# A change to a kernel

A Trainium2 kernel in raw Bass. Each change is traced through the code before it is run; then its result is given, and at the end why.

## The inputs

The reference program's inputs, by name, type and shape:

~~~text
x: float32 [2, 1024, 256]
ctx_1024: float32 [2, 64, 256]
mask_Bx1xSxS2_bk1: bool [2, 1, 1024, 64]
L0_attn_WQ: float32 [16, 16, 256]
L0_attn_WK: float32 [16, 16, 256]
L0_attn_WV: float32 [16, 16, 256]
L0_attn_WO: float32 [16, 256, 16]
L0_xattn_Wq: float32 [256, 256]
L0_xattn_bq: float32 [256]
L0_xattn_Wk: float32 [256, 256]
L0_xattn_bk: float32 [256]
L0_xattn_Wv: float32 [256, 256]
L0_xattn_bv: float32 [256]
L0_xattn_Wo: float32 [256, 256]
L0_xattn_bo: float32 [256]
L0_ffn_input_ids: int32 [2, 128]
L0_ffn_gate_w: float32 [16, 256]
L0_ffn_gate_b: float32 [16]
L0_ffn_w13: float32 [16, 256, 256]
L0_ffn_w2: float32 [16, 256, 128]
L0_ffn_w13_s: float32 [256, 256]
L0_ffn_w2_s: float32 [256, 128]
~~~

## The kernel

This version passes the check below. Parts that the changes do not touch are left out, as marked.

~~~python
from contextlib import ExitStack
import concourse.bass as bass
from concourse import mybir
F32 = mybir.dt.float32
F32R = mybir.dt.float32r
BF16 = mybir.dt.bfloat16
U8 = mybir.dt.uint8
I32 = mybir.dt.int32
U32 = mybir.dt.uint32
ALU = mybir.AluOpType
ACT = mybir.ActivationFunctionType
AX = mybir.AxisListType
P = 128
B, S, D, H, DH = 2, 1024, 256, 16, 16
KC = D // P
T = B * S
NT = T // P
TB = S // P
S2 = 64
E, TOPK, INTER = 16, 4, 128
XR = D + E + TOPK + 1
REGION = T + P
# ... lines 23 to 28 stand in the diff
SCALE = DH ** -0.5
NEG = -1e30
MASKED = -4e15
HG = 4
NG = B * H // HG
GB = H // HG
VW = DH + 1
HS = 32
SPLIT_Q = (0, 1, 2, 0, 1, 0)
SPLIT_K = (0, 0, 0, 1, 1, 2)
KR = len(SPLIT_Q) * DH
# ... lines 40 to 52 stand in the diff
        _w = min(CH, P * (_i + 1) - CH * _c)
        if _w > 0:
            _n = min(HG, CH // _w)
            A_JOBS += [(_i, _c, _w, _h, _n) for _h in range(0, HG, _n)]
NA = len(A_JOBS)
B_JOBS = [(c, j, pr) for c in range(NC) for j in range((c + 1) * CH // P) for pr in range(2)]
# ... lines 59 to 93 left out
def vector_order(g):
# ... lines 95 to 97 left out
    m = out.index(("M", 0))
    early = [s for s in out[:m] if s[0] == "A2"]
# ... lines 100 to 107 stand in the diff
    for step in range(2 * NT + LAGS["I"]):
        for kind, lag in LAGS.items():
# ... lines 110 to 123 left out
        for kind, after, c in SHARED_STEPS:
# ... lines 125 to 130 left out
        for kind, b in (("U", s + 2), ("T", s + 4), ("H", s + 1), ("D", s)):
# ... lines 132 to 134 left out
def build(nc, a, out, qk_parts, l_dram, slots, sums_of, marks):
    with ExitStack() as ctx:
        def sb(name, shape, dt):
            return ctx.enter_context(nc.sbuf_tensor(name, shape, dt))
        def sem(name):
            return ctx.enter_context(nc.semaphore(name))
        def wait(eng, s, value):
            if not isinstance(value, int) or value > 0:
                eng.wait_ge(s, value)
# ... lines 144 to 149 left out
        xT = sb("x_T", [P, KC, T], F32)
# ... lines 151 to 157 left out
        ks = stacks[:, 14336:20480].bitcast(BF16).rearrange("p (u h s) -> p u h s", u=3, h=HG)
        vg_flat = vg[:].rearrange("p u t h v -> p (u t h v)")
# ... lines 160 to 166 stand in the diff
        temps = sb("temps", [P, 6144], F32)
# ... lines 168 to 173 left out
        on_mem = sb("o_norm", [P, NG * S], F32)
# ... lines 175 to 182 left out
        sg = ct[:, 0:1024].rearrange("p (u s) -> p u s", u=2)
# ... lines 184 to 196 stand in the diff
        w_mem = sb("w_o1_xqkv", [P, 2048], F32)
        wo1 = w_mem[:, 0:512].rearrange("p (c n) -> p c n", c=GB // 2)
        wxq, wxk, wxv = (w_mem[:, 512 * i:512 * i + 512].rearrange("p (c n) -> p c n", c=KC) for i in (1, 2, 3))
        used = [0]
# ... lines 201 to 206 stand in the diff
        bk = sb("b_k", [P, 2], F32)
        gw = sb("gate_w", [P, KC, E], F32)
# ... lines 209 to 211 left out
        identf = sb("ident_f", [P, P], F32)
# ... lines 213 to 229 left out
        biased_mem = over_w(NT * (E + TOPK))
# ... lines 231 to 235 left out
        comb = over_w(NT * E).rearrange("p (t e) -> p t e", t=NT)
        mpick = over_w(NT * E // 2).bitcast(BF16).rearrange("p (t e) -> p t e", t=NT)
        msum = over_w(NGR * E // 2).bitcast(BF16).rearrange("p (q e) -> p q e", q=NGR)
        mtile = over_w(E)
        vrow = over_w(GMAX * E).rearrange("p (t e) -> p t e", t=GMAX)
        rtop = over_w(NT * 8).rearrange("p (t e) -> p t e", t=NT)
        ridx = over_w(NT * TOPK).bitcast(I32).rearrange("p (t k) -> p t k", t=NT)
# ... lines 243 to 251 stand in the diff
        assert used[0] <= 2048
        brow = onehot[:, E:E + 1]
# ... lines 254 to 260 stand in the diff
        earlier = causA
        assert stacks_at == vg_at + 4 * 3072 and temps_at == stacks_at + 4 * 20480
# ... lines 263 to 266 left out
        s13s = nc.alloc_sbuf_tensor_at("s13_split", [P, 2, KC * 2 * INTER], F32R, offset=temps_at + 4 * 4096)
# ... lines 268 to 271 left out
        xs_h = nc.alloc_sbuf_tensor_at("x_high", [P, KC, T], F32R, offset=on_at)
        xs_l = nc.alloc_sbuf_tensor_at("x_low", [P, KC, T], F32R, offset=xT_at)
# ... lines 274 to 278 left out
        ps = ctx.enter_context(nc.psum_tensor("ps", [P, 8, CH], F32))
# ... lines 280 to 294 left out
        l_spread = [sem(f"l_spread{u}") for u in range(2)]
        b_ready, b_exp, pv_done, o_kept, l_moved, l_recip, o_done, vg_ready = (
            sem(n) for n in ("b_ready", "b_exp", "pv_done", "o_kept", "l_moved", "l_recip", "o_done", "vg_ready"))
        y_ready, ln_in, ln_chain, ln_pow, ln_done, xT_ready, xT_kept = (
            sem(n) for n in ("y_ready", "ln_in", "ln_chain", "ln_pow", "ln_done", "xT_ready", "xT_kept"))
        kv_ready, kv_kept, mask_ready, xq_ready, xq_kept = (
            sem(n) for n in ("kv_ready", "kv_kept", "mask_ready", "xq_ready", "xq_kept"))
        xs_ready, xs_max, xs_sub, xp_exp, xpT_ready, xpT_kept, xo_recip, xo_norm, xoT_ready = (
# ... lines 303 to 309 stand in the diff
        scattered = [sem(f"scattered{q}") for q in range(NGR)]
        tab_out, tab_in, rows_in, padded = (sem(n) for n in ("tab_out", "tab_in", "rows_in", "padded"))
        ln_shift = sem("ln_shift")
        w_hi, w_lo, xs_hi, xs_lo, h_hi, h_lo = (sem(n) for n in ("w_hi", "w_lo", "xs_hi", "xs_lo", "h_hi", "h_lo"))
        g_ready, g_silu, h_done, moe_y, y_added = (
            sem(n) for n in ("g_ready", "g_silu", "h_done", "moe_y", "y_added"))
        xb_in = [sem(f"block_in{u}") for u in range(XB)]
        xb_T, xb_hi, xb_lo, gu_ready, gu_silu, hb_done, hb_T, hb_hi, hb_lo, yb_ready, c_ready = (
# ... lines 318 to 324 stand in the diff
        V_BANKS = (6, 7, 6, 7, 6, 2, 3, 4)
        QK = [(b, o, t) for b in range(B) for o in range(2) for t in range(2)]
# ... lines 327 to 339 left out
        P1_DVE += [_tail[2]] + _tail[:2] + _tail[3:]
# ... lines 341 to 347 stand in the diff
            return (1, b // 4 + 1) if b % 4 == 3 else (0, b + 1 - (b + 1) // 4)
        KV_TILES = (5, 15)
# ... lines 350 to 358 left out
        def _(sp):
# ... lines 360 to 434 left out
            for i in range(4):
                some = slice(4 * i, 4 * i + 4)
                sp.dma_start(w13r[:, some, 1], a["w13"][:, some]).then_inc(ld_we[i], 16)
                sp.dma_start(w2r[:, some, 1], a["w2"][:, some]).then_inc(ld_we[i], 16)
            sp.dma_start(consts, a["consts"]).then_inc(ld_const, 16)
# ... lines 440 to 443 left out
            sp.wait_ge(o_scaled, NG)
# ... lines 445 to 469 stand in the diff
                if b % XB4 == 0:
                    upto = min(b + XB4, NBK)
                    _, four = nc.values_load_multi_w_load_instructions(
                        tabrow[1:2, b:upto], engines=[mybir.EngineType.SP], min_val=0, max_val=ROWS - P,
# ... lines 474 to 481 stand in the diff
                                 sums_of[0:TOPK * T].rearrange("(k p j) d -> p k j d", k=TOPK, p=P)
# ... lines 483 to 488 left out
        def _(pool):
# ... lines 490 to 549 left out
            def w_low(e):
                pool.wait_ge(w_hi, 2 * e + 2)
                for raw, high, low in zip(raw_of(e), part_of(e, 0), part_of(e, 1)):
# ... lines 553 to 559 stand in the diff
                power(t)
# ... lines 561 to 565 left out
            for kind, n in XO:
# ... lines 567 to 577 left out
                if kind == "C":
                    q, t, k = n
                    if (t, k) == (FIRST[q], 0):
                        pool.wait_ge(r_index, q + 1)
                        pool.wait_ge(r_comb, q + 1)
                        pool.wait_ge(ln_done, NT + FIRST[q + 1])
                    pool.indirect_dma_start(
                        slots, bass.IndirectOffsetOnAxis(ridx[:, t, k:k + 1].bitcast(U32), 0),
                        xe[:, t, :], None).then_inc(scattered[q], 16)
            for b in range(NBK):
# ... lines 588 to 594 stand in the diff
                act.wait_ge(qk_ready, n + 1)
# ... lines 596 to 598 left out
                nc.scalar.activation(parts[:, n % 2, 0, :], src, ACT.Copy).then_inc(part_a, 1)
# ... lines 600 to 650 left out
            def shared(c):
                act.wait_ge(g_ready, c + 1)
                wait(act, h_done, c - 1)
                nc.scalar.activation(sg[:, c % 2, :], ps[:, c % 2, :], ACT.Silu).then_inc(g_silu, 1)
                act.wait_ge(h_done, c + 1)
                wait(act, moe_y, c - 1)
                if c == 0:
                    act.wait_ge(xo_ready, 2 * NT)
                if c == 1:
                    act.wait_ge(y_ready, 2 * NT)
                nc.scalar.activation(hs[c % 2][:, 0], hT[:, c % 2, :], ACT.Copy).then_inc(h_hi, 1)
            def x_high(c):
                act.wait_ge(xT_kept, NT + 4 * c + 4)
# ... lines 664 to 669 stand in the diff
                    if n >= 2:
# ... lines 671 to 690 left out
                if kind == "X":
                    act.wait_ge(xT_ready, NT + n + 1)
                    nc.scalar.activation(xT[:, :, P * n:P * n + P],
                                         ps[:, 7, 0:D].rearrange("p (c s) -> p c s", c=KC),
                                         ACT.Copy).then_inc(xT_kept, 1)
                if kind == "L":
                    act.wait_ge(r_logit, n + 1)
                    size = GROUPS[n]
                    nc.scalar.activation(score[:, FIRST[n]:FIRST[n + 1], :],
                                         ps[:, 7, D:D + size * E].rearrange("p (t e) -> p t e", t=size),
                                         ACT.Exp, scale=-1.0).then_inc(r_kept, 1)
                    for c in CHUNKS_OF[n]:
# ... lines 703 to 715 stand in the diff
                    if b >= 3:
                        act.wait_ge(gu_ready, b - 2)
                    else:
                        act.wait_ge(g_ready, 4)
                    nc.scalar.activation(xsp[b % 3][:, 0].rearrange("p k s -> p (k s)"), ps[:, b % 2, 0:D],
                                         ACT.Copy).then_inc(xb_hi, 1)
# ... lines 722 to 728 left out
                if kind == "H":
# ... lines 730 to 732 left out
                    else:
                        act.wait_ge(moe_y, 4)
                    nc.scalar.activation(hsp[:, b % 3, 0], ps[:, 4 + b % 2, 0:P], ACT.Copy).then_inc(hb_hi, 1)
# ... lines 736 to 744 stand in the diff
                wait(act, ln_shift, NT + c)
# ... lines 746 to 751 left out
        def _(dve):
# ... lines 753 to 756 left out
            def group(g, order):
                for kind, n in order:
                    if kind in ("A", "A2"):
# ... lines 760 to 764 left out
                        nc.vector.tensor_reduce(nmx[:, c, h0:h0 + nh, i],
                                                ps[:, A_BANKS[n % 3], 0:w * nh].rearrange("p (h k) -> p h k", h=nh),
                                                axis=AX.X, op=ALU.max, negate=True).then_inc(a_max, 1)
# ... lines 768 to 836 left out
            for t in range(NT + 1):
                if KV_TILES[0] <= t < KV_TILES[1]:
                    span = KV_TILES[1] - KV_TILES[0]
                    at = t - KV_TILES[0]
# ... lines 841 to 859 left out
            def link(instruction, n=1):
                instruction.then_inc(r_chain, 1)
                steps[0] += n
                dve.wait_ge(r_chain, steps[0])
            def norm_shift(n, slot):
# ... lines 865 to 870 stand in the diff
                    dve.wait_ge(filled, 12)
                dve.wait_ge(r_kept, q + 1)
# ... lines 873 to 909 left out
            def slot_rows(q):
# ... lines 911 to 914 left out
                link(nc.vector.tensor_tensor(vrow[:, 0:size], rank, mpick[:, tiles], ALU.mult))
# ... lines 916 to 948 stand in the diff
                dve.wait_ge(r_logit, GROUP_OF[c][-1] + 1)
                nc.vector.tensor_tensor(xs_l[:, :, CH * c:CH * c + CH], xT[:, :, CH * c:CH * c + CH],
                                        xs_h[:, :, CH * c:CH * c + CH], ALU.subtract).then_inc(xs_lo, 1)
            def shared(c):
                dve.wait_ge(g_silu, c + 1)
                wait(dve, h_hi, c - 1)
                wait(dve, h_lo, c - 1)
                nc.vector.tensor_tensor(hT[:, c % 2, :], ps[:, 2 + c % 2, :], sg[:, c % 2, :],
                                        ALU.mult).then_inc(h_done, 1)
                dve.wait_ge(h_hi, c + 1)
                wait(dve, moe_y, c - 1)
                nc.vector.tensor_tensor(hs[c % 2][:, 1], hT[:, c % 2, :], hs[c % 2][:, 0],
                                        ALU.subtract).then_inc(h_lo, 1)
            def add_shared(c):
                dve.wait_ge(moe_y, c + 1)
                for q in GROUP_OF[c]:
                    dve.wait_ge(scattered[q], 16 * TOPK * GROUPS[q])
                for i in range(4):
                    t = 4 * c + i
                    nc.vector.tensor_tensor(x[:, t, :], y_of(c, i), x[:, t, :], ALU.add).then_inc(y_added, 1)
            for kind, n in XO:
# ... lines 970 to 1002 left out
                if kind == "I":
# ... lines 1004 to 1022 stand in the diff
                at, blocks = XB4 * g % XB, slice(XB4 * g, XB4 * g + n)
                link(nc.vector.tensor_tensor(ctmp[:, 0:n], xblk[:, at:at + n, D:D + E], ohb[:, blocks, 0:E], ALU.mult))
                link(nc.vector.reduce_sum(cblk[:, blocks], ctmp[:, 0:n], axis=AX.X))
                link(nc.vector.tensor_tensor(later[:, 0:n], xblk[:, at:at + n, D + E:D + E + TOPK],
                                             own[:, blocks].unsqueeze(2).to_broadcast([P, n, TOPK]), ALU.is_gt))
# ... lines 1028 to 1035 stand in the diff
                    if b >= 3:
                        dve.wait_ge(gu_ready, b - 2)
                    nc.vector.tensor_tensor(xsp[b % 3][:, 1].rearrange("p k s -> p (k s)"), ps[:, b % 2, 0:D],
                                            xsp[b % 3][:, 0].rearrange("p k s -> p (k s)"),
# ... lines 1040 to 1045 stand in the diff
                        dve.wait_ge(hb_T, b - 2)
                    else:
                        dve.wait_ge(h_hi, 4)
                        dve.wait_ge(h_lo, 4)
                    nc.vector.tensor_tensor(hblk[:, b % 3, :], ps[:, 2 + b % 2, INTER:2 * INTER], gsil[:, b % 3, :],
                                            ALU.mult).then_inc(hb_done, 1)
                if kind == "H":
                    dve.wait_ge(hb_hi, b + 1)
                    nc.vector.tensor_tensor(hsp[:, b % 3, 1], ps[:, 4 + b % 2, 0:P], hsp[:, b % 3, 0],
                                            ALU.subtract).then_inc(hb_lo, 1)
# ... lines 1056 to 1064 stand in the diff
                dve.wait_ge(ld_acc[c], 32)
                dve.wait_ge(y_added, 4 * c + 4)
                nc.vector.tensor_tensor(x[:, tiles], x[:, tiles], accb[:, 0, tiles], ALU.add).then_inc(acc_in, 1)
# ... lines 1068 to 1104 left out
        def _(pe):
# ... lines 1106 to 1220 left out
            for t in range(NT + 4):
# ... lines 1222 to 1237 left out
                if s >= 0 and s % 4 == 3:
                    pe.wait_ge(xT_kept, s + 1)
                    for o in range(2):
                        if s >= 4:
                            pe.wait_ge(xq_kept, s // 4 * 2 + o - 1)
                        for k in range(KC):
# ... lines 1244 to 1261 stand in the diff
                    for n, (hp, wp) in enumerate(PASSES):
                        last = nc.tensor.matmul(y_of(c, i), hs[c % 2][:, hp, P * i:P * i + P], s2s[:, wp],
                                                start=(i % 2 == 0 and n == 0), stop=(n == 2),
                                                skip_group_check=True)
                last.then_inc(moe_y, 1)
            oT_turned, ranked = [0], [0]
            def ranks(q):
# ... lines 1269 to 1271 left out
                    pe.wait_ge(ld_const, 48)
# ... lines 1273 to 1278 stand in the diff
                for i in range(size - 1):
# ... lines 1280 to 1282 left out
                if q:
                    nc.tensor.matmul(rank, ones, msum[:, q - 1].unsqueeze(1).to_broadcast([P, size, E]),
# ... lines 1285 to 1291 stand in the diff
            pe.wait_ge(ln_in, NT)
            pe.wait_ge(xT_kept, NT)
            pe.wait_ge(kv_kept, 20)
# ... lines 1295 to 1297 left out
            for kind, n in XO:
# ... lines 1299 to 1314 left out
                if kind == "V":
# ... lines 1316 to 1319 left out
                    for r in range(4):
                        at = 2 * VW * (4 * o + r)
# ... lines 1322 to 1348 left out
                if kind == "L":
                    pe.wait_ge(xT_kept, NT + FIRST[n + 1])
                    pe.wait_ge(xT_kept, NT + tiles)
                    logits = n + 1
                    for t in range(FIRST[n], FIRST[n + 1]):
                        at = D + E * (t - FIRST[n])
                        for k in range(KC):
                            last = nc.tensor.matmul(ps[:, 7, at:at + E], xT[:, k, P * t:P * t + P],
# ... lines 1357 to 1374 stand in the diff
            for kind, b in BLOCKS:
                if kind == "T":
                    pe.wait_ge(xb_in[b % XB], 16 * (b // XB + 1))
# ... lines 1378 to 1387 stand in the diff
                        _, four = nc.values_load_multi_w_load_instructions(
                            tabrow[0:1, b:upto], engines=[mybir.EngineType.PE], min_val=0, max_val=E - 1,
                            skip_runtime_bounds_check_because="clamped by VectorE")
                        expert.update(zip(range(b, upto), four))
                if kind == "U":
# ... lines 1393 to 1398 stand in the diff
                            last = nc.tensor.matmul(ps[:, 2 + b % 2, 0:D], xsp[b % 3][:, xp, k, :],
                                                    w13s[:, bass.ds(expert[b], 1), wp, at:at + 2 * INTER],
                                                    start=(k == 0 and n == 0), stop=(k == KC - 1 and n == 2))
                    last.then_inc(gu_ready, 1)
                if kind == "H":
                    pe.wait_ge(hb_done, b + 1)
                    if b >= 2:
# ... lines 1406 to 1411 stand in the diff
                    if b >= 2:
# ... lines 1413 to 1415 left out
                    else:
                        pe.wait_ge(xT_kept, 2 * NT)
                        pe.wait_ge(r_kept, NGR)
# ... lines 1419 to 1436 left out
def kernel(**inputs):
# ... lines 1438 to 1467 left out
    row, col = np.arange(P)[:, None], np.arange(P)[None, :]
# ... lines 1469 to 1473 left out
    base[0], base[1], base[2] = T * np.arange(E), P * np.arange(E), 1
    data["slot_base"] = base.reshape(P, 4 * E).astype(bf)
# ... lines 1476 to 1482 stand in the diff
    nc = bacc.Bacc("TRN2", target_bir_lowering=False, num_devices=1)
# ... lines 1484 to 1491 left out
    slots = nc.dram_tensor("expert_slots", (ROWS, XR), F32, kind="Internal").ap()
    sums_of = nc.dram_tensor("expert_outputs", (TOPK * T + (2 * E - 1) * P, D), F32, kind="Internal").ap()
    marks = nc.dram_tensor("block_marks", (NBK + 1, E + 1), F32, kind="Internal").ap()
# ... lines 1495 to 1498 left out
~~~

## The check

Each version is built for the chip and then run in the instruction-level simulator with its race detector on. The run must end, and the outputs must be finite and agree with the reference within bounds. A version can fail by a data race, a semaphore race, a deadlock, NaN or inf, wrong values, a read of memory that it has not written, or a refusal by the build. The simulator fills memory that was never written with NaN and refuses most reads of bytes that still belong to an earlier tile. The race detector takes semaphore waits and drains, with what follows from them, as order. Queue order serves between TensorE's matmuls and transposes, except in the row-tile case below; on another engine it does not order a compute instruction's write after an earlier compute instruction's read, whatever the distance. It also counts as data races, when nothing orders them, two engines on one PSUM bank and 32-partition quadrant, reads included; two matmuls from different row tiles of one tiling mode into one bank and quadrant; and two Pool instructions in which different Q7 cores both read or both write the same 16 partitions, the cores being counted from each operand's start partition. A wait on an engine's compute instruction covers its earlier compute instructions. Most reads of SBUF or PSUM bytes last written under another tensor's name are refused, padding included.

## Change 1, to the kernel above

~~~diff
--- before.py
+++ after.py
@@ -23,6 +23,7 @@
 ROWS = E * REGION + (E - 1) * P
 NBK = T * TOPK // P + E - 1
 XB, XB4 = 8, 4
+YB = 8
 PASSES = ((0, 0), (0, 1), (1, 0))
 ROUTE_SCALE = 2.5
 EPS = 1e-5
@@ -40,13 +41,16 @@
 KM = KR + 3
 CH = 512
 NC = S // CH
-GROUPS = (4, 4, 4, 2, 1, 1)
+GROUPS = (2, 4, 2, 2, 2, 2, 2)
 NGR = len(GROUPS)
 FIRST = [sum(GROUPS[:q]) for q in range(NGR + 1)]
 GMAX = max(GROUPS)
 CHUNKS_OF = [[c for c in range(T // CH) if FIRST[q] < 4 * c + 4 <= FIRST[q + 1]] for q in range(NGR)]
 GROUP_OF = [[q for q in range(NGR) if FIRST[q] < 4 * c + 4 and FIRST[q + 1] > 4 * c] for c in range(T // CH)]
 PIECES = 3
+EARLY = 5
+NB1 = 32
+assert -(-(FIRST[EARLY] * P * TOPK - E * (P - 1)) // P) >= NB1
 A_JOBS = []
 for _i in range(TB):
     for _c in range(NC):
@@ -100,8 +104,9 @@
     return [s for s in out[:m] if s[0] != "A2"] + [out[m]] + early + out[m + 1:]
 LAGS = {"S": 0, "T": 2, "V": 4, "N": 4, "P": 5, "O": 5, "Y": 6, "Z": 7, "X": 8, "L": 9, "R": 9, "M": 10, "Q": 10,
         "W": 11, "K": 12, "I": 12}
-SHARED_STEPS = (("G", 3, 0), ("G", 5, 1), ("E", 5, 0), ("E", 7, 1), ("D", 7, 0), ("A", 8, 0), ("G", 9, 2), ("D", 9, 1),
-                ("E", 10, 2), ("A", 10, 1), ("D", 11, 2), ("A", 12, 2))
+SHARED_STEPS = (("G", 3, 0), ("G", 4, 1), ("G", 4, 2), ("G", 5, 3), ("E", 5, 0), ("B", 5, 0), ("E", 6, 1), ("D", 6, 0),
+                ("U", 7, 0), ("D", 7, 1), ("A", 7, 0), ("A", 8, 1), ("G", 8, 4), ("G", 9, 5), ("E", 10, 2), ("G", 10, 6),
+                ("G", 10, 7), ("D", 11, 2), ("E", 11, 3), ("A", 11, 2))
 def x_order():
     out, waiting = [], []
     ends = {2 * FIRST[q + 1] - 1: q for q in range(NGR)}
@@ -160,7 +165,8 @@
         kbd = vg_flat[:, 0:2048].rearrange("p (o b h k) -> p o b h k", o=2, b=B, h=8)
         vbd = vg_flat[:, 2048:2048 + B * H * VW].rearrange("p (b r v) -> p b r v", b=B, r=8)
         xblk = vg_flat[:, 0:XB * XR].rearrange("p (u n) -> p u n", u=XB)
-        consts = vg_flat[:, 2730:2730 + 306]
+        consts = vg_flat[:, 2730:2730 + 306 + E]
+        c127 = vg_flat[:, 3036:3036 + E]
         c128, bcol, b128, erow = consts[:, 0:16], consts[:, 16:17], consts[:, 17:18], consts[:, 18:34]
         tri = consts[:, 34:290].rearrange("p (e f) -> p e f", e=E)
         numbers = consts[:, 290:306]
@@ -184,13 +190,13 @@
         hT = ct[:, 1024:2048].rearrange("p (u s) -> p u s", u=2)
         gsil = ct[:, 0:384].rearrange("p (u s) -> p u s", u=3)
         hblk = ct[:, 1024:1408].rearrange("p (u s) -> p u s", u=3)
-        yb = on_mem[:, 1024:2048].rearrange("p (u d) -> p u d", u=4)
-        marked = on_mem[:, 2560:2560 + (NBK + 1) * (E + 1)]
-        ohb = marked.rearrange("p (b e) -> p b e", e=E + 1)
+        yb = xT[:].rearrange("p c t -> p (c t)")[:, 0:YB * D].rearrange("p (u d) -> p u d", u=YB)
         wqkv_mem = sb("w_qkv", [P, KC * 3 * D], F32)
         wqkv = wqkv_mem[:, :].rearrange("p (c n) -> p c n", c=KC)
         bv = wqkv_mem[:, 0:D]
         bo = wqkv_mem[:, D:2 * D]
+        marked = wqkv_mem[:, 0:(NBK + 1) * (E + 1)]
+        ohb = marked.rearrange("p (b e) -> p b e", e=E + 1)
         mask_words = wqkv_mem[:, 2 * D:2 * D + NT * S2 // 4].bitcast(mybir.dt.uint32)
         mask8 = mask_words.bitcast(U8).rearrange("p (t k) -> p t k", t=NT)
         mask = wqkv_mem[:, 3 * D:3 * D + NT * S2 // 2].bitcast(BF16).rearrange("p (t k) -> p t k", t=NT)
@@ -201,6 +207,7 @@
         def over_w(words):
             used[0] += words
             return w_mem[:, used[0] - words:used[0]]
+        kept_y = [sb("shared_y", [P, 4, D], F32)[:], on_mem[:, 2560:3584].rearrange("p (t d) -> p t d", t=4)]
         wxo = sb("w_xo", [P, KC, D], F32)
         ctxT = sb("ctx_T", [P, KC, B, 2, S2], F32)
         bq = sb("b_q", [P, 2], F32)
@@ -243,9 +250,10 @@
         prow = over_w(E).bitcast(I32)
         nblk, endb, gcol, gend = over_w(E), over_w(E), over_w(E + 1), over_w(E)
         bexp, bfirst = over_w(1), over_w(1)
-        bcol_kept = over_w(1)
+        bcol_kept, bused = over_w(1), over_w(1)
         tabF = over_w(2)
         onehot = over_w(E + 1)
+        used_e = over_w(E)
         own = sb("own_row", [P, NBK + 1], F32)[:]
         cblk = over_w(NBK + 1)
         idxs = over_w(NBK + 1).bitcast(I32)
@@ -254,7 +262,7 @@
         ctmp = rtop.rearrange("p t e -> p (t e)")[:, 0:XB4 * E].rearrange("p (u e) -> p u e", u=XB4)
         later = rtop.rearrange("p t e -> p (t e)")[:, XB4 * E:XB4 * (E + TOPK)].rearrange("p (u k) -> p u k", u=XB4)
         place = rtop.rearrange("p t e -> p (t e)")[:, XB4 * (E + TOPK):XB4 * (E + TOPK + 1)]
-        above = biased_mem[:, 0:E * E].rearrange("p (e i) -> p e i", e=E)
+        above = comb
         tabrow = picked_mem[0:2, 0:P].bitcast(I32)
         ones = nmx[:].rearrange("p c h i -> p (c h i)").bitcast(BF16)
         slot_base = nm[:].rearrange("p u n -> p (u n)")[:, 0:2 * E].bitcast(BF16)
@@ -303,7 +311,7 @@
             sem(n) for n in ("xs_ready", "xs_max", "xs_sub", "xp_exp", "xpT_ready", "xpT_kept", "xo_recip", "xo_norm",
                              "xoT_ready"))
         xo_ready, xo_kept, bo_added = sem("xo_ready"), sem("xo_kept"), sem("bo_added")
-        r_kept = sem("r_kept")
+        r_kept, y_moved = sem("r_kept"), sem("y_moved")
         r_logit, r_chain = sem("r_logit"), sem("r_chain")
         r_comb, r_rank, r_index, r_ends, r_table, r_turned = (
             sem(n) for n in ("r_comb", "r_rank", "r_index", "r_ends", "r_table", "r_turned"))
@@ -318,7 +326,7 @@
             sem(n) for n in ("xb_T", "xb_hi", "xb_lo", "gu_ready", "gu_silu", "hb_done", "hb_T", "hb_hi", "hb_lo",
                              "yb_ready", "c_ready"))
         yb_kept = [sem(f"yb_kept{u}") for u in range(2)]
-        landed = [sem(f"landed{u}") for u in range(4)]
+        landed = [sem(f"landed{u}") for u in range(YB)]
         ld_acc = [sem(f"ld_acc{c}") for c in range(4)]
         acc_in, acc_sum, ln_root = sem("acc_in"), sem("acc_sum"), sem("ln_root")
         block = ctx.enter_context(nc.Block())
@@ -341,7 +349,7 @@
         XO = x_order()
         BLOCKS = block_steps()
         routed = []
-        PADS_SP = E // 2
+        PADS_AT, LATE_AT, TURN_AT, ADD_AT = 10, 27, 16, 40
         def y_of(c, i):
             return ps[:, c % 2 + 2 * (i // 2), D * (i % 2):D * (i % 2) + D]
         def kept_by(b):
@@ -445,25 +453,42 @@
             sp.dma_start(s13r[:, 1], a["w13"][:, SHARED]).then_inc(ld_ws, 16)
             sp.dma_start(s2r[:, 1], a["w2"][:, SHARED]).then_inc(ld_ws, 16)
             sp.dma_start(slots[E * REGION:ROWS, :], a["pad"][E * P:]).then_inc(padded, 16)
-            sp.wait_ge(r_ends, 1)
-            _, ends = nc.values_load_multi_w_load_instructions(
-                prow[0:1, 0:PADS_SP], engines=[mybir.EngineType.SP], min_val=0, max_val=E * REGION - P,
-                skip_runtime_bounds_check_because="clamped by VectorE")
-            for e in range(PADS_SP):
-                sp.dma_start(slots[bass.ds(ends[e], P), :], a["pad"][P * e:P * e + P]).then_inc(padded, 16)
             sp.wait_ge(r_table, 1)
-            sp.dma_start(marks, onehot[0:NBK + 1]).then_inc(tab_out, 16)
+            sp.dma_start(marks[0:NB1], onehot[0:NB1]).then_inc(tab_out, 16)
+            sp.wait_ge(kv_kept, 20)
+            sp.wait_ge(xs_ready, 2 * NT)
+            sp.wait_ge(bo_added, NT)
+            sp.wait_ge(tab_out, 16)
+            sp.dma_start(marked[:, 0:NB1 * (E + 1)], marks[0:NB1].rearrange("b e -> (b e)").unsqueeze(0)
+                         .to_broadcast([P, NB1 * (E + 1)])).then_inc(rows_in, 16)
             sp.wait_ge(tab_in, 1)
-            sp.wait_ge(padded, 16 * (E + 1))
-            for q in range(NGR):
+            sp.wait_ge(xo_ready, 2 * NT)
+            for q in range(EARLY):
                 sp.wait_ge(scattered[q], 16 * TOPK * GROUPS[q])
-            sp.wait_ge(xo_ready, 2 * NT)
+            ends = []
             for b in range(NBK):
-                if b == XB:
-                    sp.wait_ge(tab_out, 16)
-                    sp.wait_ge(g_ready, 4)
-                    sp.dma_start(marked, marks.rearrange("b e -> (b e)").unsqueeze(0)
-                                 .to_broadcast([P, (NBK + 1) * (E + 1)])).then_inc(rows_in, 16)
+                if b == PADS_AT:
+                    sp.wait_ge(r_ends, 1)
+                    for e in range(0, E, XB4):
+                        _, some = nc.values_load_multi_w_load_instructions(
+                            prow[0:1, e:e + XB4], engines=[mybir.EngineType.SP], min_val=0, max_val=E * REGION - P,
+                            skip_runtime_bounds_check_because="clamped by VectorE")
+                        ends += some
+                if 0 <= b - PADS_AT < E:
+                    e = b - PADS_AT
+                    sp.dma_start(slots[bass.ds(ends[e], P), :], a["pad"][P * e:P * e + P]).then_inc(padded, 16)
+                if b == LATE_AT:
+                    sp.wait_ge(r_table, 2)
+                    sp.dma_start(marks[NB1:NBK + 1], onehot[NB1:NBK + 1]).then_inc(tab_out, 16)
+                if b == LATE_AT + 2:
+                    sp.wait_ge(tab_out, 32)
+                    sp.dma_start(marked[:, NB1 * (E + 1):], marks[NB1:NBK + 1].rearrange("b e -> (b e)").unsqueeze(0)
+                                 .to_broadcast([P, (NBK + 1 - NB1) * (E + 1)])).then_inc(rows_in, 16)
+                if b == NB1:
+                    sp.wait_ge(tab_in, 2)
+                    sp.wait_ge(padded, 16 * (E + 1))
+                    for q in range(EARLY, NGR):
+                        sp.wait_ge(scattered[q], 16 * TOPK * GROUPS[q])
                 if b >= XB:
                     sp.wait_ge(xb_T, b - XB + 1)
                     sp.wait_ge(c_ready, (b - XB) // XB4 + 1)
@@ -474,8 +499,8 @@
                         skip_runtime_bounds_check_because="clamped by VectorE")
                 sp.dma_start(xblk[:, b % XB, :], slots[bass.ds(four[b % XB4], P), :]).then_inc(xb_in[b % XB], 16)
             sp.wait_ge(yb_ready, NBK)
-            for u in range(4):
-                sp.wait_ge(landed[u], 16 * len(range(u, NBK, 4)))
+            for u in range(YB):
+                sp.wait_ge(landed[u], 16 * len(range(u, NBK, YB)))
             for c in range(4):
                 for u in range(2):
                     sp.dma_start(accb[:, 2 * u:2 * u + 2, 4 * c:4 * c + 4, :],
@@ -553,7 +578,7 @@
                     nc.gpsimd.tensor_tensor(low, raw, high, ALU.subtract).then_inc(w_lo, 1)
             def x_low(c):
                 pool.wait_ge(xs_hi, c + 1)
-                pool.wait_ge(r_logit, c + 1)
+                pool.wait_ge(r_logit, GROUP_OF[c][-1] + 1)
                 nc.gpsimd.tensor_tensor(xs_l[:, :, CH * c:CH * c + CH], xT[:, :, CH * c:CH * c + CH],
                                         xs_h[:, :, CH * c:CH * c + CH], ALU.subtract).then_inc(xs_lo, 1)
             for t in range(NT):
@@ -588,7 +613,7 @@
                 u, kept = kept_by(b)
                 pool.wait_ge(yb_kept[u], kept)
                 pool.indirect_dma_start(sums_of, bass.IndirectOffsetOnAxis(idxs[:, b:b + 1].bitcast(U32), 0),
-                                        yb[:, b % 4, :], None).then_inc(landed[b % 4], 16)
+                                        yb[:, b % YB, :], None).then_inc(landed[b % YB], 16)
         @block.scalar
         def _(act):
             def part_a_of(n):
@@ -664,6 +689,11 @@
                 act.wait_ge(xs_ready, 2 * (4 * c + 4))
                 nc.scalar.activation(xs_h[:, :, CH * c:CH * c + CH], xT[:, :, CH * c:CH * c + CH],
                                      ACT.Copy).then_inc(xs_hi, 1)
+            def move_y(c):
+                act.wait_ge(moe_y, c + 1)
+                for u in range(2):
+                    nc.scalar.activation(kept_y[c - 2][:, 2 * u:2 * u + 2].rearrange("p t d -> p (t d)"),
+                                         ps[:, c % 2 + 2 * u, :], ACT.Copy).then_inc(y_moved, 1)
             for kind, n in XO:
                 if kind == "S":
                     act.wait_ge(xs_sub, n + 1)
@@ -703,13 +733,9 @@
                         x_high(c)
                 if kind == "E":
                     shared(n)
-            act.wait_ge(r_ends, 1)
-            _, ends = nc.values_load_multi_w_load_instructions(
-                prow[0:1, PADS_SP:E], engines=[mybir.EngineType.Activation], min_val=0, max_val=E * REGION - P,
-                skip_runtime_bounds_check_because="clamped by VectorE")
-            for e in range(PADS_SP, E):
-                act.dma_start(slots[bass.ds(ends[e - PADS_SP], P), :], a["pad"][P * e:P * e + P]).then_inc(padded, 16)
-            shared(3)
+                if kind == "A" and n >= 2:
+                    move_y(n)
+            move_y(3)
             for kind, b in BLOCKS:
                 if kind == "T":
                     act.wait_ge(xb_T, b + 1)
@@ -736,9 +762,9 @@
                 if kind == "D" and kept_by(b)[0] == 0:
                     act.wait_ge(yb_ready, b + 1)
                     act.wait_ge(c_ready, b // XB4 + 1)
-                    if b >= 4:
-                        act.wait_ge(landed[b % 4], 16 * (b // 4))
-                    nc.scalar.activation(yb[:, b % 4, :], ps[:, 6 + b % 2, 0:D], ACT.Identity,
+                    if b >= YB:
+                        act.wait_ge(landed[b % YB], 16 * (b // YB))
+                    nc.scalar.activation(yb[:, b % YB, :], ps[:, 6 + b % 2, 0:D], ACT.Identity,
                                          scale=cblk[:, b:b + 1]).then_inc(yb_kept[0], 1)
             for c in range(4):
                 act.wait_ge(ln_chain, 3 * LN3_BASE + 9 * c + 9)
@@ -865,6 +891,7 @@
                 dve.wait_ge(ln_pow, n + 1)
                 nc.vector.scalar_tensor_tensor(nmr[:, slot:slot + 1], mv[:, slot, 0:1], -1.0, rstd[:, slot:slot + 1],
                                                ALU.mult, ALU.mult).then_inc(ln_shift, 1)
+            total = mtile
             def route_scores(q):
                 tiles = slice(FIRST[q], FIRST[q + 1])
                 if q == 0:
@@ -916,33 +943,68 @@
                 for i in range(size - 1):
                     nc.vector.max(rtop[:, FIRST[q] + i, :], vrow[:, i, :]).then_inc(r_chain, 1)
                 link(nc.vector.max(rtop[:, end, :], vrow[:, size - 1, :]), size)
+                if q in (EARLY - 1, NGR - 1):
+                    link(nc.vector.tensor_copy(total, ps[:, 5, D + GMAX * E:D + (GMAX + 1) * E]))
                 if q == NGR - 1:
-                    link(nc.vector.tensor_copy(mtile, ps[:, 5, D + GMAX * E:D + (GMAX + 1) * E]))
-                    nc.vector.tensor_tensor(prow, mtile, erow, ALU.add).then_inc(r_ends, 1)
+                    nc.vector.tensor_tensor(prow, total, erow, ALU.add).then_inc(r_ends, 1)
                 link(nc.vector.tensor_scalar(slots_of[:, tiles], rtop[:, tiles, 0:TOPK], -1.0, None, ALU.add))
                 nc.vector.tensor_scalar(ridx[:, tiles, :], rtop[:, tiles, 0:TOPK], -1.0, None,
                                         ALU.add).then_inc(r_index, 1)
-            def block_table():
-                total = mtile
-                dve.wait_ge(r_index, NGR)
+            def count_blocks(limits):
                 link(nc.vector.tensor_tensor(above, total.unsqueeze(2).to_broadcast([P, E, E]),
-                                             c128.unsqueeze(1).to_broadcast([P, E, E]), ALU.is_gt))
+                                             limits.unsqueeze(1).to_broadcast([P, E, E]), ALU.is_gt))
                 link(nc.vector.reduce_sum(nblk, above, axis=AX.X))
+            def ends_of_blocks():
                 link(nc.vector.tensor_tensor(above, nblk.unsqueeze(1).to_broadcast([P, E, E]), tri, ALU.mult))
                 link(nc.vector.reduce_sum(endb, above, axis=AX.X))
+            def experts_of_blocks():
                 link(nc.vector.memset(gcol, 1.0))
                 link(nc.vector.tensor_scalar(gcol[:, 1:E + 1], endb, bcol, None, ALU.is_le))
+                link(nc.vector.tensor_tensor(onehot[:, 0:E], gcol[:, 0:E], gcol[:, 1:E + 1], ALU.subtract))
+                link(nc.vector.tensor_tensor(gend, gcol[:, 1:E + 1], endb, ALU.mult))
+            def rows_of_blocks():
                 link(nc.vector.reduce_sum(bexp, gcol[:, 1:E + 1], axis=AX.X))
-                link(nc.vector.tensor_tensor(gend, gcol[:, 1:E + 1], endb, ALU.mult))
                 link(nc.vector.reduce_max(bfirst, gend, axis=AX.X))
                 link(nc.vector.tensor_scalar(brow, bexp, float(REGION), b128, ALU.mult, ALU.add))
+            def early_table():
+                dve.wait_ge(r_index, EARLY)
+                count_blocks(c127)
+                ends_of_blocks()
+                link(nc.vector.tensor_tensor(gend, endb, nblk, ALU.subtract))
+                link(nc.vector.tensor_scalar(gend, gend, float(NB1), None, ALU.min))
+                link(nc.vector.scalar_tensor_tensor(used_e, endb, float(NB1), gend, ALU.min, ALU.subtract))
+                experts_of_blocks()
+                rows_of_blocks()
                 link(nc.vector.scalar_tensor_tensor(brow, bfirst, -float(P), brow, ALU.mult, ALU.add))
-                link(nc.vector.tensor_scalar(brow, brow, float(ROWS - P), None, ALU.min))
-                link(nc.vector.tensor_copy(tabF[:, 1:2], brow))
+                link(nc.vector.tensor_scalar(tabF[:, 1:2], brow, float(ROWS - P), None, ALU.min))
                 link(nc.vector.tensor_scalar(tabF[:, 0:1], bexp, float(E - 1), None, ALU.min))
-                link(nc.vector.tensor_tensor(onehot[:, 0:E], gcol[:, 0:E], gcol[:, 1:E + 1], ALU.subtract))
                 link(nc.vector.tensor_copy(bcol_kept, bcol))
                 nc.vector.memset(cblk, 0.0).then_inc(r_table, 1)
+            def late_table(part):
+                if part == 0:
+                    dve.wait_ge(r_index, NGR)
+                    count_blocks(c128)
+                if part == 1:
+                    link(nc.vector.tensor_tensor(nblk, nblk, used_e, ALU.subtract))
+                    ends_of_blocks()
+                if part == 2:
+                    dve.wait_ge(tab_out, 16)
+                    link(nc.vector.tensor_scalar(endb, endb, float(NB1), None, ALU.add))
+                    experts_of_blocks()
+                if part == 3:
+                    rows_of_blocks()
+                    link(nc.vector.tensor_scalar(bfirst, bfirst, float(NB1), None, ALU.max))
+                if part == 4:
+                    link(nc.vector.tensor_tensor(gend, onehot[:, 0:E], used_e, ALU.mult))
+                    link(nc.vector.reduce_sum(bused, gend, axis=AX.X))
+                    link(nc.vector.tensor_tensor(bused, bused, bfirst, ALU.subtract))
+                    link(nc.vector.scalar_tensor_tensor(brow, bused, float(P), brow, ALU.mult, ALU.add))
+                if part == 5:
+                    dve.wait_ge(r_turned, 1)
+                    link(nc.vector.tensor_scalar(tabF[:, 1:2], brow, float(ROWS - P), None, ALU.min))
+                    nc.vector.tensor_scalar(tabF[:, 0:1], bexp, float(E - 1), None, ALU.min).then_inc(r_table, 1)
+            def keep_table(blocks, turned):
+                nc.vector.tensor_copy(tabrow[:, blocks], turned[:, blocks]).then_inc(tab_in, 1)
             def x_low(c):
                 dve.wait_ge(xs_hi, c + 1)
                 dve.wait_ge(xs_lo, c)
@@ -1004,19 +1066,22 @@
                     slot_rows(n)
                 if kind == "M":
                     for c in CHUNKS_OF[n]:
-                        if c == 2:
+                        if c >= 2:
                             x_low(c)
                 if kind == "E":
                     shared(n)
-                if kind == "A":
+                if kind == "A" and n < 2:
                     add_shared(n)
-            block_table()
-            x_low(3)
-            dve.wait_ge(r_turned, 1)
-            nc.vector.tensor_copy(tabrow, ps[0:2, 5, 0:P]).then_inc(tab_in, 1)
-            shared(3)
-            add_shared(3)
+                if kind == "B":
+                    early_table()
+                if kind == "U":
+                    dve.wait_ge(r_turned, 1)
+                    keep_table(slice(0, NB1), ps[0:2, 5, 0:P])
             def block_weights(g):
+                if XB4 * g in (0, NB1):
+                    blocks = slice(0, NB1) if g == 0 else slice(NB1, NBK + 1)
+                    dve.wait_ge(rows_in, 16 if g == 0 else 32)
+                    link(nc.vector.tensor_scalar(own[:, blocks], ohb[:, blocks, E], bcol_kept, None, ALU.add))
                 n = min(XB4, NBK - XB4 * g)
                 for b in range(XB4 * g, XB4 * g + n):
                     dve.wait_ge(xb_in[b % XB], 16 * (b // XB + 1))
@@ -1028,8 +1093,11 @@
                 link(nc.vector.reduce_sum(place[:, 0:n], later[:, 0:n], axis=AX.X))
                 nc.vector.scalar_tensor_tensor(idxs[:, blocks], place[:, 0:n], float(T), xblk[:, at:at + n, XR - 1],
                                                ALU.mult, ALU.add).then_inc(c_ready, 1)
-            dve.wait_ge(rows_in, 16)
-            link(nc.vector.tensor_scalar(own, ohb[:, :, E], bcol_kept, None, ALU.add))
+            def add_kept(t):
+                q = max(q for q in range(NGR) if FIRST[q] <= t)
+                dve.wait_ge(scattered[q], 16 * TOPK * GROUPS[q])
+                dve.wait_ge(y_moved, (t - 8) // 2 + 1)
+                nc.vector.tensor_tensor(x[:, t, :], kept_y[t // 4 - 2][:, t % 4, :], x[:, t, :], ALU.add).then_inc(y_added, 1)
             for kind, b in BLOCKS:
                 if kind == "T":
                     dve.wait_ge(xb_hi, b + 1)
@@ -1040,6 +1108,13 @@
                                             ALU.subtract).then_inc(xb_lo, 1)
                     if b % XB4 == XB4 - 1 or b == NBK - 1:
                         block_weights(b // XB4)
+                    if 4 <= b < 10:
+                        late_table(b - 4)
+                    if b == TURN_AT:
+                        dve.wait_ge(xb_T, b + 1)
+                        keep_table(slice(NB1, NBK), ps[0:2, b % 2, D:D + P])
+                    if b >= ADD_AT and b % 4 == 1 and (b - ADD_AT) // 4 < 8:
+                        add_kept(8 + (b - ADD_AT) // 4)
                 if kind == "U":
                     dve.wait_ge(gu_silu, b + 1)
                     if b >= 3:
@@ -1056,9 +1131,9 @@
                 if kind == "D" and kept_by(b)[0] == 1:
                     dve.wait_ge(yb_ready, b + 1)
                     dve.wait_ge(c_ready, b // XB4 + 1)
-                    if b >= 4:
-                        dve.wait_ge(landed[b % 4], 16 * (b // 4))
-                    nc.vector.tensor_scalar(yb[:, b % 4, :], ps[:, 7, 0:D], cblk[:, b:b + 1], None,
+                    if b >= YB:
+                        dve.wait_ge(landed[b % YB], 16 * (b // YB))
+                    nc.vector.tensor_scalar(yb[:, b % YB, :], ps[:, 7, 0:D], cblk[:, b:b + 1], None,
                                             ALU.mult).then_inc(yb_kept[1], 1)
             def add_blocks(c):
                 tiles = slice(4 * c, 4 * c + 4)
@@ -1244,18 +1319,23 @@
                             last = nc.tensor.matmul(ps[:, 6 + o, :], wxq[:, k, P * o:P * o + P],
                                                     xT[:, k, P * (s - 3):P * (s + 1)], start=(k == 0), stop=(k == KC - 1))
                         last.then_inc(xq_ready, 1)
-            def project(c):
-                wait(pe, y_added, 4 * (c - 1))
+            def project(c, part):
+                if c < 2 and part == 0:
+                    pe.wait_ge(xs_sub, 2 * NT - 1 + c)
+                if c < 2 and part == 1:
+                    pe.wait_ge(xpT_kept, 2 * NT - 1 + c)
+                if c >= 2:
+                    pe.wait_ge(y_added, 4 * (c - 1))
                 pe.wait_ge(w_lo, 2 * E + 2)
                 pe.wait_ge(xs_lo, c + 1)
-                for part in range(2):
-                    for k in range(KC):
-                        for n, (wp, xp) in enumerate(PASSES):
-                            at = 2 * INTER * k + P * part
-                            last = nc.tensor.matmul(ps[:, 2 * part + c % 2, :], s13s[:, wp, at:at + P],
-                                                    (xs_l if xp else xs_h)[:, k, CH * c:CH * c + CH],
-                                                    start=(k == 0 and n == 0), stop=(k == KC - 1 and n == 2))
-                last.then_inc(g_ready, 1)
+                for k in range(KC):
+                    for n, (wp, xp) in enumerate(PASSES):
+                        at = 2 * INTER * k + P * part
+                        last = nc.tensor.matmul(ps[:, 2 * part + c % 2, :], s13s[:, wp, at:at + P],
+                                                (xs_l if xp else xs_h)[:, k, CH * c:CH * c + CH],
+                                                start=(k == 0 and n == 0), stop=(k == KC - 1 and n == 2))
+                if part:
+                    last.then_inc(g_ready, 1)
             def down(c):
                 pe.wait_ge(h_lo, c + 1)
                 for i in range(4):
@@ -1273,6 +1353,8 @@
                 else:
                     pe.wait_ge(r_index, q)
                 pe.wait_ge(xo_kept, oT_turned[0])
+                if q >= EARLY:
+                    pe.wait_ge(tab_in, 1)
                 size, first = GROUPS[q], FIRST[q]
                 rank = ps[:, 5, D:D + size * E].rearrange("p (t e) -> p t e", t=size)
                 nc.tensor.matmul(rank, earlier[:], mpick[:, first:first + size], start=True, stop=False)
@@ -1285,7 +1367,7 @@
                                      start=False, stop=False)
                 last = nc.tensor.matmul(rank, ones, slot_base[:, 0:size * E].rearrange("p (t e) -> p t e", t=size),
                                         start=False, stop=True)
-                if q == NGR - 1:
+                if q in (EARLY - 1, NGR - 1):
                     last = nc.tensor.matmul(ps[:, 5, D + GMAX * E:D + (GMAX + 1) * E], ones, msum[:, q], start=True,
                                             stop=True)
                 last.then_inc(r_rank, 1)
@@ -1357,18 +1439,16 @@
                                                     gw[:, k, :], start=(k == 0), stop=(k == KC - 1))
                     last.then_inc(r_logit, 1)
                 if kind == "G":
-                    if n < 2:
-                        pe.wait_ge(xs_sub, 2 * NT)
-                        pe.wait_ge(xpT_kept, 2 * NT - 1 + n)
-                    project(n)
+                    project(n // 2, n % 2)
+                if kind == "U":
+                    pe.wait_ge(r_table, 1)
+                    pe.wait_ge(xo_kept, oT_turned[0])
+                    pe.wait_ge(r_index, ranked[0])
+                    nc.tensor.transpose(ps[0:2, 5, 0:P], tabF, identf[:]).then_inc(r_turned, 1)
                 if kind == "D":
                     down(n)
                 if kind == "K":
                     ranks(n)
-            pe.wait_ge(r_table, 1)
-            pe.wait_ge(r_index, NGR)
-            nc.tensor.transpose(ps[0:2, 5, 0:P], tabF, identf[:]).then_inc(r_turned, 1)
-            project(3)
             down(3)
             expert = {}
             pe.wait_ge(tab_in, 1)
@@ -1378,10 +1458,15 @@
                     if b >= 2:
                         pe.wait_ge(xb_lo, b - 1)
                     else:
-                        pe.wait_ge(y_added, 12 + 4 * b)
+                        pe.wait_ge(y_moved, 2 * b + 1)
+                    if b in (NB1, TURN_AT + 2):
+                        pe.wait_ge(tab_in, 2)
                     for k in range(KC):
                         last = nc.tensor.transpose(ps[:, b % 2, P * k:P * k + P], xblk[:, b % XB, P * k:P * k + P],
                                                    identf[:])
+                    if b == TURN_AT:
+                        pe.wait_ge(r_table, 2)
+                        last = nc.tensor.transpose(ps[0:2, b % 2, D:D + P], tabF, identf[:])
                     last.then_inc(xb_T, 1)
                     if b % XB4 == 0:
                         upto = min(b + XB4, NBK)
@@ -1393,6 +1478,8 @@
                     pe.wait_ge(xb_lo, b + 1)
                     if b >= 2:
                         pe.wait_ge(hb_done, b - 1)
+                    else:
+                        pe.wait_ge(y_moved, 2 * b + 2)
                     for k in range(KC):
                         for n, (wp, xp) in enumerate(PASSES):
                             at = 2 * INTER * k
@@ -1406,6 +1493,8 @@
                         pe.wait_ge(hb_lo, b - 1)
                     elif b == 0:
                         pe.wait_ge(xo_norm, NT)
+                    else:
+                        pe.wait_ge(r_index, NGR)
                     nc.tensor.transpose(ps[:, 4 + b % 2, 0:P], hblk[:, b % 3, :], identf[:]).then_inc(hb_T, 1)
                 if kind == "D":
                     pe.wait_ge(hb_lo, b + 1)
@@ -1476,7 +1565,8 @@
     lower = (np.arange(E)[None, :] <= np.arange(E)[:, None]).reshape(-1)
     data["consts"] = np.concatenate([np.broadcast_to(P * np.arange(E), (P, E)), row, P * row,
                                      np.broadcast_to(REGION * np.arange(E), (P, E)),
-                                     np.broadcast_to(lower, (P, E * E)), NT * row + np.arange(NT)[None, :]], axis=1).astype(np.float32)
+                                     np.broadcast_to(lower, (P, E * E)), NT * row + np.arange(NT)[None, :],
+                                     np.broadcast_to(P * np.arange(E) + P - 1, (P, E))], axis=1).astype(np.float32)
     data["pad"] = np.concatenate([np.zeros(((2 * E - 1) * P, XR - 1)),
                                   TOPK * T + np.arange((2 * E - 1) * P)[:, None]], axis=1).astype(np.float32)
     data["hm"] = (row // DH == np.arange(8)[None, :]).astype(np.float32)
~~~

### Trace

1. The diff, hunk by hunk.
 - YB=8; GROUPS becomes (2,4,2,2,2,2,2); EARLY=5 and NB1=32, with an assert.
 - SHARED_STEPS splits G into halves and adds B and U.
 - consts grows by 16 columns (`c127`).
 - `yb` moves to `x_T`, and `marked` to `w_qkv`.
 - `kept_y` is new, `bused` and `used_e` are added, and `above` becomes `comb`.
 - Semaphores: `y_moved` is new and `landed` becomes 8.
 - SP: the marks DMA is in two parts, with pads and late waits inside the block loop.
 - Pool: `x_low` wait and `yb` index.
 - ACT: `move_y`; its pads leave.
 - DVE: `early_table`, `late_table`, `keep_table`, `add_kept`.
 - PE: `project(c, part)`, an early transpose, a second transpose at b=16, new waits.
 - Host: 16 more const columns.

2. Constants. FIRST = 0,2,6,8,10,12,14,16, so NGR=7. The assert gives 12·128·4 − 16·127 = 4112, which rounds up to 33 blocks, ≥ 32. NBK=79. `consts` ends at 2730+322 = 3052 < 3072, and `xblk` ends at 8·277 = 2216. The host row is 16+1+1+16+256+16+16 = 322, which matches.

3. Space. `shared_y` adds 4 KiB; over_w grows by 8 (msum) + 1 + 16 = 25 words. Neither total can be formed, since allocations are left out. Nothing printed shows an overrun.

4. Could the step order deadlock? `ranks(5)` waits `tab_in` 1, so U must precede K(5) on PE, while B needs I(4). Group ends fall at steps 3,11,15,19,23,27,31. I(4) is at 23+12 = 35 and K(5) at 27+12 = 39. The lines placing SHARED_STEPS are left out. The old A at 12 fits the last step, 43, if "after" counts from step 31. Then B follows step 36 and U follows step 38, both inside the window. G(4) follows 39 and needs `y_added` 4 (A0 at 38) and x_low(2) (M(4) at 33). G(6) follows 41, with x_low(3) at M(6)=41 and A1 at 39. E3 follows G(7). This reading is consistent throughout.

5. PSUM banks in the projections. `project(0,0)` writes bank 0 after `xs_sub` 31, and (0,1) writes bank 2 after `xpT_kept` 31; c=1 waits for 32. The alternating-bank lines are left out, but the counts 31 and 32 fit two banks. project(3) writes banks 1 and 3 after `y_added` 8. down(2) uses banks 0 and 2 after `h_lo` 3, which follows both reads of shared(2).

6. Is the hand-over to the blocks complete? move_y(2) raises `y_moved` 1 (bank 0) and 2 (bank 2); move_y(3) raises 3 (bank 1) and 4 (bank 3). T0 waits 1, U0 waits 2, T1 waits 3, U1 waits 4: `2 * b + 1`, `2 * b + 2`. Each bank is released by its own read. H at b=1 writes bank 5 after `r_index` NGR.

7. Does `kept_y[1]`, on_mem 2560:3584, hit `x_high` still in use? Those words are k=1, tokens 512 to 1535. ACT writes them after `moe_y` 4, behind every projection on PE; PE had waited for all `xs_lo`. Written and read as on_mem. Closed. add_kept runs at b=41,45,…,69 for t=8…15 and waits `y_moved` 1…4, so `y_added` ends at 16.

8. `yb` on `x_T` words 0:2048 overlays `x_low`. Its first write follows `yb_ready`, later than all PE projections. Pool's scatter reads under the same name. Reuse at b=8 waits landed[0] ≥ 16, at b=78 landed[6] ≥ 144, which is nine scatters: 6,14,…,70. The final SP wait counts range(u,79,8), so nothing is missed.

9. `marked` over `w_qkv` words 0:1360 covers bv, bo and both masks. SP waits `kv_kept` 20, `xs_ready` 2·NT and `bo_added` NT. The mask's reader is left out; its bf16 form suits a TensorE operand, which `xs_ready` covers.

10. Early table. `c127` yields floor(total/128). `used_e` = min(endb,32) − min(endb−nblk,32), the blocks taken by each expert. Rows are e·REGION + 128·(b−bfirst), only complete early blocks. Later scatters land at or beyond the early total and pads at the final ends, so the early reads touch other rows. SP waits scattered[0..4] first, the rest and all pads at b=32.

11. Late table. ceil(total) − used, prefix sums, +32; bfirst = max(·,32); brow = e·REGION + 128·(b + used − bfirst). For an unused block, onehot is all zero and brow is 16·REGION + 128·(b−total), total ≥ 64, at most 14 blocks past the start: pad rows. Dropping the clamp on the marked value changes nothing there. Partitions below 32 may hold negative values, but only columns 32:79 are kept.

12. Is `onehot` overwritten under its DMA? Part 2 waits `tab_out` 16 first. The second marks DMA waits `r_table` 2, later than that DVE wait, so the increments cannot mix. `rows_in` 32 can only follow `c_ready`, itself after the wait for 16. `tabF` is rewritten in part 5 after `r_turned` 1.

13. The turn at b=16. PE waits `r_table` 2, raised at DVE T9. It writes bank 0 columns 256:384. ACT reads bank 0 at the same `xb_T`; do the two readers collide? DVE's T step first waits `xb_hi` b+1, so ACT has finished. PE T18 waits `tab_in` 2 before writing bank 0 again. SP at b=27 and 29 needs `xb_T` 20 and 22, with no cycle back.

14. `above` = `comb` and `total` = `mtile` are now used while groups 5 and 6 are pending; likewise `tabrow` in `picked_mem`. R(5) is at 36, just before B. Whether it leaves live data in comb or mtile lies in left-out lines 873 to 909. The later Q and W stages fall at 37 and 38, after B has consumed total. No printed line shows a clobber.

15. U writes bank 5 after `xo_kept` and `r_index` 5. DVE alone then reads it, and ranks(5) waits `tab_in` 1.

16. Weighing. The riskiest new access is the bank 0 read of the turned table, closed by `dve.wait_ge(xb_hi, b + 1)` and PE's `tab_in` 2. The residual doubts are the early reuse of comb and mtile and 4 KiB of space. The forecast is that it passes.

Verdict before the run: it passes the check (chance of passing: 69 in 100).

### Result

The version passed the check. It also gave the right result on a Trainium2 chip.

## Why change 1 passed

A near version failed with a data race:

~~~text
PsumBankConflict: PSUM bank conflict (core 0): Activation READ(ps) and the earlier PE WRITE(ps) both use PSUM bank 0, partitions 0-31, and nothing orders them: the earlier instruction is PE instruction #2318 and engine Activation is only synchronized with PE instructions through #2317.
Prior Instruction I-11491 :  PE Matmult wait:S[r_table]>=2 out=[dt.float32@ps_set+256:[[4096, 2], [1, 128]]] in=[dt.float32@ident_f_set:[[128, 128], [1, 128]], dt.float32@w_o1_xqkv_set+1853:[[2048, 128], [1, 2]]] start_tensor_calc=True stop_tensor_calc=True is_transpose=True tile_size=(128, 32) tile_position=(0, 0)  update:S[r_turned]++1
[cut]
~~~

From that version to this one (the hunks that bear on the fault; one other is left out):

~~~diff
--- before.py
+++ after.py
@@ -1004,6 +1004,5 @@
                     link(nc.vector.tensor_scalar(tabF[:, 1:2], brow, float(ROWS - P), None, ALU.min))
                     nc.vector.tensor_scalar(tabF[:, 0:1], bexp, float(E - 1), None, ALU.min).then_inc(r_table, 1)
-            def keep_table(blocks, turned, part):
-                dve.wait_ge(r_turned, part + 1)
+            def keep_table(blocks, turned):
                 nc.vector.tensor_copy(tabrow[:, blocks], turned[:, blocks]).then_inc(tab_in, 1)
             def x_low(c):
@@ -1077,5 +1076,6 @@
                     early_table()
                 if kind == "U":
-                    keep_table(slice(0, NB1), ps[0:2, 5, 0:P], 0)
+                    dve.wait_ge(r_turned, 1)
+                    keep_table(slice(0, NB1), ps[0:2, 5, 0:P])
             def block_weights(g):
                 if XB4 * g in (0, NB1):
@@ -1112,5 +1112,6 @@
                         late_table(b - 4)
                     if b == TURN_AT:
-                        keep_table(slice(NB1, NBK), ps[0:2, b % 2, D:D + P], 1)
+                        dve.wait_ge(xb_T, b + 1)
+                        keep_table(slice(NB1, NBK), ps[0:2, b % 2, D:D + P])
                     if b >= ADD_AT and b % 4 == 1 and (b - ADD_AT) // 4 < 8:
                         add_kept(8 + (b - ADD_AT) // 4)
@@ -1464,8 +1465,8 @@
                         last = nc.tensor.transpose(ps[:, b % 2, P * k:P * k + P], xblk[:, b % XB, P * k:P * k + P],
                                                    identf[:])
-                    last.then_inc(xb_T, 1)
                     if b == TURN_AT:
                         pe.wait_ge(r_table, 2)
-                        nc.tensor.transpose(ps[0:2, b % 2, D:D + P], tabF, identf[:]).then_inc(r_turned, 1)
+                        last = nc.tensor.transpose(ps[0:2, b % 2, D:D + P], tabF, identf[:])
+                    last.then_inc(xb_T, 1)
                     if b % XB4 == 0:
                         upto = min(b + XB4, NBK)
~~~

The easiest place to break is the table transpose at `TURN_AT` = 16. It writes two partitions of `ps[0:2, b % 2, D:D + P]`, bank 0, columns 256 to 383. ACT reads columns 0 to 255 of the same bank as soon as `xb_T` reaches 17. Disjoint columns do not help: the message, the stated check and the Trainium skill's PSUM page all count a conflict per bank and 32-partition quadrant.

This version assigns `last` to the table transpose, and `last.then_inc(xb_T, 1)` stands after it, so ACT's wait covers that write too. In the near version `last.then_inc(xb_T, 1)` stood before the table transpose, which signalled only `r_turned`. ACT could then start its read while that transpose was still unordered against it. The message shows exactly this: the write with `wait:S[r_table]>=2` and `update:S[r_turned]++1` is PE #2318, and ACT is synchronized only through #2317, likely the last block transpose, which carried `xb_T`.

DVE's later read follows `dve.wait_ge(xb_hi, b + 1)`, so ACT's bank 0 read is done by then. PE does not write bank 0 again before `pe.wait_ge(tab_in, 2)` at b = 18. The early table in bank 5 keeps its own `r_turned` wait.

The trace in hindsight. Step 13 chose the right place but closed only part of it. It tested ACT's read against DVE's, and reuse at T18. It did not test PE's table write against ACT's read, nor quote the placement of `last.then_inc(xb_T, 1)`; step 16 likewise credits only `xb_hi` and `tab_in` 2. Steps 3, 4, 5, 9 and 14 rested partly on left-out lines. The pass settles, for the run made, that the build fits, the step order does not deadlock, and the early reuse of `comb` and `mtile` gives right values. The chip gave the right result as well.

To carry over. When an extra matmul or transpose is put into a PSUM bank that another engine reads on an existing semaphore, check that this semaphore's increment sits on the last write to that bank and quadrant or on a later TensorE compute instruction, or that the extra write waits until that read is done, even where the columns differ.
